# A change to a kernel

A Trainium2 kernel in Tile for eight cores. Each change is traced through the code before it is run; then its result is given, and at the end why.

## The inputs

From the reference program:

~~~python
kernel_name = 'mk_flamingo_gated_d1_seqx_r4_180e52'
~~~

The reference program's inputs, by name, type and shape, before any split over the cores:

~~~text
x: bfloat16 [8, 512, 256]
ctx_768: bfloat16 [8, 512, 192]
g_xattn: bfloat16 [1]
g_ffn: bfloat16 [1]
L0_xattn_Wq: bfloat16 [256, 256]
L0_xattn_Wk: bfloat16 [256, 192]
L0_xattn_Wv: bfloat16 [256, 192]
L0_xattn_Wo: bfloat16 [256, 256]
L0_xattn_bo: bfloat16 [256]
L0_ffn_router_ln_scale: bfloat16 [256]
L0_ffn_router_ln_bias: bfloat16 [256]
L0_ffn_router_w: bfloat16 [8, 256]
L0_ffn_router_b: bfloat16 [8]
L0_ffn_expert_ln_scale: bfloat16 [8, 256]
L0_ffn_expert_ln_bias: bfloat16 [8, 256]
L0_ffn_w1: bfloat16 [8, 1024, 256]
L0_ffn_b1: bfloat16 [8, 1024]
L0_ffn_w2: bfloat16 [8, 256, 1024]
L0_ffn_b2: bfloat16 [8, 256]
~~~

## The kernel

This version passes the check below. Parts that the changes do not touch are left out, as marked.

~~~python
import contextlib
import concourse.bass as bass
import concourse.tile as tile
from concourse import mybir
from concourse.libnrt import PhysicalAddress, logical_to_physical_core_id
from concourse.replica_groups import get_dma_mask_from_physical
ACT = mybir.ActivationFunctionType
ALU = mybir.AluOpType
AX = mybir.AxisListType
BF = mybir.dt.bfloat16
F16 = mybir.dt.float16
F32 = mybir.dt.float32
I32 = mybir.dt.int32
U32 = mybir.dt.uint32
ENG = mybir.EngineType
PSUM = bass.MemoryType.PSUM
GROUPS = [list(range(8))]
S8 = ("core_a", "core_b", "hbm")
def input_shard_spec():
    return {
        "x": (S8, None, None),
        "ctx_768": (S8, None, None),
        "L0_ffn_expert_ln_scale": (S8, None),
        "L0_ffn_expert_ln_bias": (S8, None),
        "L0_ffn_w1": (S8, None, None),
        "L0_ffn_b1": (S8, None),
        "L0_ffn_w2": (S8, None, None),
        "L0_ffn_b2": (S8, None),
    }
def kernel(tc, ins, outs):
    nc = tc.nc
    out = outs[0][:]
    ins = {k: a[:] for k, a in ins.items()}
    v, g, s, pe, sp = nc.vector, nc.gpsimd, nc.scalar, nc.tensor, nc.sync
    with (
        tc.tile_pool(name="const", bufs=1) as cp,
        tc.tile_pool(name="work", bufs=1) as wp,
        tc.tile_pool(name="wt", bufs=1) as wtp,
    ):
        x_sb = cp.tile([128, 4, 256], BF, name="x_sb")
        ctx_sb = cp.tile([128, 4, 192], BF, name="ctx_sb")
        wq_sb = cp.tile([128, 2, 256], BF, name="wq_sb")
        wk_sb = cp.tile([128, 2, 192], BF, name="wk_sb")
        wv_sb = cp.tile([128, 2, 192], BF, name="wv_sb")
        wo_sb = cp.tile([128, 2, 256], BF, name="wo_sb")
        w1_sb = cp.tile([128, 8, 256], BF, name="w1_sb")
        w2_sb = cp.tile([128, 2, 1024], BF, name="w2_sb")
        ident = cp.tile([128, 128], BF, name="ident")
        nident = cp.tile([128, 128], BF, name="nident")
        tri = cp.tile([128, 128], BF, name="tri")
        ones = cp.tile([128, 128], BF, name="ones")
        zz = cp.tile([128, 512], BF, name="zz")
        mhalf = cp.tile([128, 4], F32, name="mhalf")
        vec = cp.tile([14, 128], BF, name="vec")
        vecr = cp.tile([6, 128], BF, name="vecr")
        g2 = cp.tile([128, 2], BF, name="g2")
        bo_sb = cp.tile([1, 256], BF, name="bo_sb")
        rw_sb = cp.tile([8, 256], BF, name="rw_sb")
        rb_bc = cp.tile([128, 8], BF, name="rb_bc")
        iota = cp.tile([128, 1025], F16, name="iota")
        iota32 = cp.tile([128, 1025], I32, name="iota32")
        ap = tc.alloc_tile_pool(name="attn", bufs=1)
        vaug = ap.tile([128, 4, 4, 65], BF, name="vaug")
        kT = [ap.tile([128, 512], BF, name=f"kT{p}") for p in range(2)]
        qT = [ap.tile([128, 512], BF, name=f"qT{h}") for h in range(4)]
        mine1 = wtp.tile([128, 2062], BF, name="mine1")
        mine2 = wtp.tile([128, 2048], BF, name="mine2")
        wall1 = wtp.tile([128, 8, 2062], BF, name="wall1")
        wall2 = wtp.tile([128, 8, 2048], BF, name="wall2")
        yes = [wp.tile([128, 2, 512], BF, name=f"ye{j}") for j in range(2)]
        rec = [nc.dram_tensor(f"slot_records{j}", [1024, 2], F32)[:] for j in range(8)]
        manual = contextlib.ExitStack()
        manual.enter_context(tc.manual_schedule(engines={ENG.PE, ENG.Activation, ENG.DVE, ENG.Pool, ENG.SP}))
# ... lines 74 to 102 left out
        class Norm:
            def __init__(self, src, eps, one_plus, name):
                self.src, self.eps, self.op = src, eps, one_plus
                self.st = wp.tile([128, 4, 6], F32, name=name + "_st")
                self.mv = wp.tile([128, 4, 2], F32, name=name + "_mv")
                self.ve = wp.tile([128, 4], F32, name=name + "_ve")
                self.rs = wp.tile([128, 4], F32, name=name + "_rs")
                self.mr = wp.tile([128, 4], F32, name=name + "_mr")
            def stats(self, j):
                p = slice(2 * j, 2 * j + 2)
                for i in (2 * j, 2 * j + 1):
                    v.bn_stats(out=self.st[:, i, :], in_=self.src(i))
                for i in (2 * j, 2 * j + 1):
                    v.bn_aggr(out=self.mv[:, i, :], in_=self.st[:, i, :])
                v.tensor_scalar(out=self.ve[:, p], in0=self.mv[:, p, 1], scalar1=self.op, scalar2=self.eps, op0=ALU.mult, op1=ALU.add)
                g.tensor_tensor(out=self.rs[:, p], in0=self.ve[:, p], in1=mhalf[:, p], op=ALU.pow)
        with (
            tc.tile_pool(name="ps_x1", bufs=2, space=PSUM) as ps_x1,
            tc.tile_pool(name="ps_b", bufs=3, space=PSUM) as ps_b,
            tc.tile_pool(name="ps_c", bufs=3, space=PSUM) as ps_c,
        ):
            def B():
                return ps_b.tile([128, 512], F32, name="pb")
            def C():
                return ps_c.tile([128, 512], F32, name="pc")
            def as_bf(t):
                return t[:].bitcast(BF)
            def transpose_pair(src, dst, j, alloc=C):
                t = as_bf(alloc())
                for k in range(2):
                    for i in range(2):
                        pe.transpose(t[:, k * 256 + i * 128 : k * 256 + (i + 1) * 128], src[:, 2 * j + i, k * 128 : (k + 1) * 128], ident[:])
                v.tensor_copy(dst[:, :, j * 256 : (j + 1) * 256], t[:, 0:512].rearrange("p (k t) -> p k t", k=2))
            def sq_weight(src, name, copy, alloc=C):
                w = ap.tile([128, 2, 256], BF, name=name)
                t = as_bf(alloc())
                for k in range(2):
                    for e in range(2):
                        pe.transpose(t[:, (k * 2 + e) * 128 : (k * 2 + e + 1) * 128], src[:, e, k * 128 : (k + 1) * 128], ident[:])
                copy(w[:].rearrange("p k e -> p (k e)"), t[:, 0:512])
                return w
            def kv_weight(src, name, copy):
                w = ap.tile([96, 2, 256], BF, name=name)
                t = as_bf(C())
                for k in range(2):
                    for e in range(2):
                        pe.transpose(t[0:96, (k * 2 + e) * 128 : (k * 2 + e + 1) * 128], src[:, e, k * 96 : (k + 1) * 96], ident[:])
                copy(w[:].rearrange("p k e -> p (k e)"), t[0:96, 0:512])
                return w
            def warm(n, t):
                for _ in range(n):
                    pe.matmul(t[:], lhsT=zz[:, 0:128], rhs=zz[:], start=True, stop=True)
            def own_w1(k, copy):
                t = as_bf(C())
                for h in range(8):
                    pe.transpose(t[:, h * 128 : (h + 1) * 128], w1_sb[:, h, k * 128 : (k + 1) * 128], ident[:])
                copy(mine1[:, k * 1024 : (k + 1) * 1024], t)
            def pair_mm(p, wT, xT):
                m = B()
                for k in range(2):
                    pe.matmul(m[:], lhsT=wT[:, k, p * 128 : (p + 1) * 128], rhs=xT[:, k, :], start=k == 0, stop=k == 1)
                return m
            def head_copy(copy, dst, m, h):
                o = h % 2 * 64
                copy(dst[h][o : o + 64, :], m[o : o + 64, :])
            early = B()
            warm(6, early)
            xn = ap.tile([128, 4, 256], BF, name="xn")
            n1 = Norm(lambda i: x_sb[:, i, :], 1e-5, 1.0, "ln1")
            n1.stats(0)
            n1.stats(1)
            for off, src in ((0, ins["L0_ffn_router_ln_scale"]), (2, ins["L0_ffn_router_ln_bias"]), (4, ins["L0_xattn_bo"])):
                g.dma_start(vecr[off : off + 2, :], src.rearrange("(r c) -> r c", c=128))
            cT = ap.tile([96, 2, 512], BF, name="cT")
            t = as_bf(C())
            for k in range(2):
                for i in range(4):
                    pe.transpose(t[0:96, k * 512 + i * 128 : k * 512 + (i + 1) * 128], ctx_sb[:, i, k * 96 : (k + 1) * 96], ident[:])
            for k in range(2):
                s.copy(cT[:, k, :], t[0:96, k * 512 : (k + 1) * 512])
            wkT = kv_weight(wk_sb, "wkT", s.copy)
            wqT = sq_weight(wq_sb, "wqT", s.copy)
            for i in range(4):
                v.tensor_scalar(out=xn[:, i, :], in0=x_sb[:, i, :], scalar1=n1.mv[:, i, 0:1], scalar2=n1.rs[:, i : i + 1], op0=ALU.subtract, op1=ALU.mult)
            x1 = wp.tile([128, 4, 256], F32, name="x1")
            xp1 = [ps_x1.tile([128, 512], F32, name="px") for _ in range(2)]
            for j in range(2):
                pe.matmul(xp1[j][:], lhsT=ident[:], rhs=x_sb[:, 2 * j : 2 * j + 2, :], start=True, stop=True)
            xT = ap.tile([128, 2, 512], BF, name="xT")
            transpose_pair(xn, xT, 0)
            transpose_pair(xn, xT, 1)
            tokid = cp.tile([128, 4], I32, name="tokid")
            bot = ap.tile([128, 256], BF, name="bot")
            coll = contextlib.ExitStack()
            cc = coll.enter_context(tc.collective(replica_groups=GROUPS, shared_outs=[wall1[:], wall2[:]], sems=2))
            tg = cp.tile([128, 2], F32, name="tg")
            on = ap.tile([128, 4, 4, 64], BF, name="on")
            onv = on[:].rearrange("p i h d -> p i (h d)")
            oT = ap.tile([128, 2, 512], BF, name="oT")
            pT = [ap.tile([128, 4, 512], BF, name=f"pT{h}") for h in range(4)]
            rs = wp.tile([128, 4, 4], F32, name="rs")
            def probs(h, kt):
                sc = B()
                pe.matmul(sc[:], lhsT=kT[h // 2][:, kt * 128 : (kt + 1) * 128], rhs=qT[h][:], start=True, stop=True)
                s.activation(pT[h][:, kt, :], sc[:], ACT.Exp, scale=0.125)
            def probs_half(h, kt, j):
                sc = B()
                for u in range(2):
                    pe.matmul(sc[:, u * 256 : (u + 1) * 256], lhsT=kT[h // 2][:, (kt + u) * 128 : (kt + u + 1) * 128], rhs=qT[h][:, j * 256 : (j + 1) * 256], start=True, stop=True)
                s.activation(pT[h][:, kt : kt + 2, j * 256 : (j + 1) * 256], sc[:].rearrange("p (u t) -> p u t", u=2), ACT.Exp, scale=0.125)
            os = {}
            def values(h, lo=0, hi=4):
                o = os[h, lo] = C()
                for i in range(lo, hi):
                    for kt in range(4):
                        pe.matmul(o[:, i * 65 : (i + 1) * 65], lhsT=pT[h][:, kt, i * 128 : (i + 1) * 128], rhs=vaug[:, kt, h, :], start=kt == 0, stop=kt == 3)
            def normalise(h, lo=0, hi=4):
                n = hi - lo
                ov = os[h, lo][:, lo * 65 : hi * 65].rearrange("p (i d) -> p i d", i=n)
                v.reciprocal(rs[:, h, lo:hi], ov[:, :, 64])
                v.scalar_tensor_tensor(out=on[:, lo:hi, h, :], in0=ov[:, :, 0:64], scalar=tg[:, 0:1], in1=rs[:, h, lo:hi].unsqueeze(2).to_broadcast([128, n, 64]), op0=ALU.mult, op1=ALU.mult)
            def heads_to_rows(k, lo=0, hi=4):
                t = as_bf(C())
                for i in range(lo, hi):
                    pe.transpose(t[:, i * 128 : (i + 1) * 128], onv[:, i, k * 128 : (k + 1) * 128], ident[:])
                v.tensor_copy(oT[:, k, lo * 128 : hi * 128], t[:, lo * 128 : hi * 128])
            def own_w2(hh, copy):
                t = as_bf(C())
                for h in range(4):
                    for k in range(2):
                        pe.transpose(t[:, (h * 2 + k) * 128 : (h * 2 + k + 1) * 128], w2_sb[:, k, (hh * 4 + h) * 128 : (hh * 4 + h + 1) * 128], ident[:])
                copy(mine2[:, hh * 1024 : (hh + 1) * 1024], t)
            def project_v(i):
                m = C()
                for j in range(2):
                    for k in range(2):
                        pe.matmul(m[:, j * 256 : (j + 1) * 256], lhsT=cT[:, k, (i + j) * 128 : (i + j + 1) * 128], rhs=wvT[:, k, :], start=k == 0, stop=k == 1)
                v.tensor_copy(vaug[:, i : i + 2, :, 0:64], m[:].rearrange("p (j h d) -> p j h d", j=2, h=4))
            def x1_of(i):
                return xp1[i // 2][:, (i % 2) * 256 : (i % 2 + 1) * 256]
            def project_bias():
                for j in range(2):
                    pe.matmul(xp1[j][:], lhsT=ones[:], rhs=bot[:].unsqueeze(1).to_broadcast([128, 2, 256]), start=False, stop=True, skip_group_check=True)
            def project_o(k, j):
                for i in (2 * j, 2 * j + 1):
                    pe.matmul(x1_of(i), lhsT=oT[:, k, i * 128 : (i + 1) * 128], rhs=woT[:, k, :], start=False, stop=True, skip_group_check=True)
            def router_bias():
                for k in range(2):
                    pe.matmul(lps[0][:, 0:32].rearrange("p (i e) -> p i e", i=4), lhsT=bob[:, k : k + 1].to_broadcast([128, 128]), rhs=rwc[:, k : k + 1, :].to_broadcast([128, 4, 8]), start=k == 0, stop=True, skip_group_check=True)
            def router_o(k, j):
                for i in (2 * j, 2 * j + 1):
                    pe.matmul(lps[0][:, i * 8 : (i + 1) * 8], lhsT=oT[:, k, i * 128 : (i + 1) * 128], rhs=wor[:, k, :], start=False, stop=True, skip_group_check=True)
            mk = [pair_mm(0, wkT, cT)]
            s.copy(kT[0][:], mk[0][:])
            mq = [pair_mm(0, wqT, xT)]
            head_copy(s.copy, qT, mq[0], 0)
            head_copy(v.tensor_copy, qT, mq[0], 1)
            own_w1(0, v.tensor_copy)
            probs(0, 0)
            probs(0, 1)
            own_w1(1, v.tensor_copy)
            t = as_bf(C())
            pe.transpose(t[:, 0:14], vec[:], ident[0:14, 0:14])
            v.tensor_copy(mine1[:, 2048:2062], t[:, 0:14])
            i1 = cc.remote_dma_broadcast_einops(wall1[:], mine1[:], remote_sem=cc.sems[0], repeat="R p f -> S p R f")
            g.memset(vaug[:, :, :, 64], 1.0)
            probs(0, 2)
            mk.append(pair_mm(1, wkT, cT))
            v.tensor_copy(kT[1][:], mk[1][:])
            probs(0, 3)
            mq.append(pair_mm(1, wqT, xT))
            head_copy(v.tensor_copy, qT, mq[1], 2)
            head_copy(v.tensor_copy, qT, mq[1], 3)
            s.activation(tg[:], g2[:], ACT.Tanh)
            probs(1, 0)
            wvT = kv_weight(wv_sb, "wvT", v.tensor_copy)
            probs(1, 1)
            v.memset(ones[:], 1.0)
            v.memset(tri[:], 0.0)
            g.affine_select(out=tri[:], in_=tri[:], compare_op=ALU.is_ge, fill=1.0, base=0, pattern=[[-1, 128]], channel_multiplier=1)
            project_v(0)
            probs(1, 2)
            project_v(2)
            probs(1, 3)
            rps = as_bf(C())
            for k in range(2):
                pe.transpose(rps[:, k * 8 : (k + 1) * 8], rw_sb[:, k * 128 : (k + 1) * 128], ident[0:8, 0:8])
            pe.transpose(rps[:, 16:22], vecr[:], ident[0:6, 0:6])
            rv = cp.tile([128, 22], F32, name="rv")
            rwm = cp.tile([128, 2, 8], F32, name="rwm")
            rvb = cp.tile([128, 22], BF, name="rvb")
            rwb = cp.tile([128, 2, 8], BF, name="rwb")
            bob = cp.tile([128, 2], BF, name="bob")
            std1 = wp.tile([128, 4], F32, name="std1")
# ... lines 297 to 301 left out
            g.tensor_scalar(out=bob[:], in0=rv[:, 20:22], scalar1=tg[:, 0:1], scalar2=None, op0=ALU.mult)
            g.tensor_tensor(out=std1[:], in0=n1.ve[:], in1=n1.rs[:], op=ALU.mult)
            g.memset(bot[:], 0.0)
            g.tensor_scalar(out=bot[0:1, :], in0=bo_sb[:], scalar1=tg[0:1, 0:1], scalar2=None, op0=ALU.mult)
            g.iota(iota32[:], pattern=[[1, 1025]], base=0, channel_multiplier=0)
            g.tensor_copy(iota[:], iota32[:])
            g.iota(tokid[:], pattern=[[128, 4]], base=0, channel_multiplier=1)
            for a in yes:
                g.memset(a[:], 0.0)
            probs(2, 0)
            values(0)
            normalise(0)
            probs(2, 1)
            woT = sq_weight(wo_sb, "woT", v.tensor_copy)
            probs(2, 2)
            values(1)
            normalise(1)
            probs(2, 3)
            rwc = cp.tile([128, 2, 8], BF, name="rwc")
            wor = cp.tile([128, 2, 8], BF, name="wor")
            rb = cp.tile([128, 8], F32, name="rb")
            lgx = wp.tile([128, 4, 8], F32, name="lgx")
# ... lines 324 to 340 left out
            v.tensor_copy(wor[:].rearrange("p k e -> p (k e)"), wop[:, 0:16])
            v.tensor_tensor(out=lgx[:], in0=wop[:, 16:48].rearrange("p (i e) -> p i e", i=4), in1=std1[:].unsqueeze(2).to_broadcast([128, 4, 8]), op=ALU.mult)
            probs_half(3, 0, 1)
            values(2)
            normalise(2)
            probs_half(3, 2, 1)
            wtmp = wp.tile([128, 1], F32, name="wtmp")
            s.activation(wtmp[:], pT[3][:, 3, 511:512], ACT.Gelu)
            project_bias()
            lps = [B()]
            router_bias()
            values(3, 0, 2)
            normalise(3, 0, 2)
            for j in range(2):
                project_o(0, j)
                router_o(0, j)
            values(3, 2, 4)
            heads_to_rows(1, 0, 2)
            normalise(3, 2, 4)
            project_o(1, 0)
            router_o(1, 0)
            heads_to_rows(1, 2, 4)
            project_o(1, 1)
            router_o(1, 1)
            own_w2(0, s.copy)
            own_w2(1, s.copy)
            i2 = cc.remote_dma_broadcast_einops(wall2[:], mine2[:], remote_sem=cc.sems[1], repeat="R p f -> S p R f")
            idle = B()
            warm(6, idle)
            z = wp.tile([128, 4, 256], BF, name="z")
            n2 = Norm(x1_of, 1e-5 * 1e-6, 1.0 + 1e-6, "ln2")
            raw = wp.tile([128, 4, 8], F32, name="raw")
            lg = wp.tile([128, 4, 8], F32, name="lg")
            m8 = wp.tile([128, 4, 8], F32, name="m8")
            ix = wp.tile([128, 4, 8], U32, name="ix")
            ixf = wp.tile([128, 4, 2], F32, name="ixf")
            eq = wp.tile([128, 2, 4, 8], BF, name="eq")
            mask = wp.tile([128, 4, 8], BF, name="mask")
            dl = wp.tile([128, 4], F32, name="dl")
            th = wp.tile([128, 4], F32, name="th")
            ci = wp.tile([1, 17], I32, name="ci")
            cnt = wp.tile([128, 8], F32, name="cnt")
            base = wp.tile([128, 9], F32, name="base")
            q1 = wp.tile([128, 4, 8], F32, name="q1")
            pos = wp.tile([128, 4, 8], F32, name="pos")
            ok = wp.tile([128, 16], F32, name="ok")
            okb = wp.tile([128, 16], BF, name="okb")
            okm = wp.tile([128, 1], BF, name="okm")
            def apply(j):
                for i in (2 * j, 2 * j + 1):
                    v.scalar_tensor_tensor(out=n2.mr[:, i : i + 1], in0=n2.mv[:, i, 0:1], scalar=-1.0, in1=n2.rs[:, i : i + 1], op0=ALU.mult, op1=ALU.mult)
                for i in (2 * j, 2 * j + 1):
                    s.activation(z[:, i, :], x1_of(i), ACT.Identity, scale=n2.rs[:, i : i + 1], bias=n2.mr[:, i : i + 1])
            def logits(j):
                p = slice(2 * j, 2 * j + 2)
                v.tensor_tensor(out=raw[:, p, :], in0=lps[0][:, j * 16 : j * 16 + 16].rearrange("p (i e) -> p i e", i=2), in1=lgx[:, p, :], op=ALU.add)
            def top2(j):
                p, tiles = slice(2 * j, 2 * j + 2), (2 * j, 2 * j + 1)
                for i in tiles:
                    v.scalar_tensor_tensor(out=lg[:, i, :], in0=raw[:, i, :], scalar=n2.rs[:, i : i + 1], in1=rb[:], op0=ALU.mult, op1=ALU.add)
                for i in tiles:
                    v.max(m8[:, i, :], lg[:, i, :])
                for i in tiles:
                    v.max_index(ix[:, i, :], m8[:, i, :], lg[:, i, :])
                v.tensor_copy(ixf[:, p, :], ix[:, p, 0:2])
                for r in range(2):
                    v.tensor_tensor(out=eq[:, r, p], in0=iota[:, 0:8].unsqueeze(1).to_broadcast([128, 2, 8]), in1=ixf[:, p, r : r + 1].to_broadcast([128, 2, 8]), op=ALU.is_equal)
                v.tensor_tensor(out=mask[:, p, :], in0=eq[:, 0, p], in1=eq[:, 1, p], op=ALU.add)
            def gates():
                v.tensor_tensor(out=dl[:], in0=m8[:, :, 1], in1=m8[:, :, 0], op=ALU.subtract)
                s.activation(th[:], dl[:], ACT.Tanh, scale=0.5)
            def keep_x1():
                for j in range(2):
                    s.copy(x1[:, 2 * j : 2 * j + 2, :].rearrange("p i d -> p (i d)"), xp1[j][:])
            def counts():
                cps = C()
                pps = C()
                for i in range(4):
                    pe.matmul(cps[:, 0:8], lhsT=ones[:], rhs=mask[:, i, :], start=i == 0, stop=i == 3)
                pe.matmul(cps[:, 8:9], lhsT=ones[:], rhs=okm[:], start=True, stop=True)
                pe.matmul(pps[:, 0:32], lhsT=tri[:], rhs=mask[:].rearrange("p i e -> p (i e)"), start=True, stop=True)
                for i in range(3):
                    n = 3 - i
                    pe.matmul(pps[:, (i + 1) * 8 : 32].rearrange("p (i e) -> p i e", e=8), lhsT=ones[:], rhs=mask[:, i : i + 1, :].to_broadcast([128, n, 8]), start=False, stop=True, skip_group_check=True)
                v.tensor_scalar(out=ci[:, 0:9], in0=cps[0:1, 0:9], scalar1=1.0, scalar2=None, op0=ALU.max)
                v.scalar_tensor_tensor(out=q1[:], in0=pps[:, 0:32].rearrange("p (i e) -> p i e", e=8), scalar=1.0, in1=mask[:], op0=ALU.add, op1=ALU.mult)
                v.tensor_copy(cnt[:], cps[:, 0:8])
                v.memset(base[:, 0:1], 0.0)
                v.tensor_tensor_scan(out=base[:, 1:9], data0=ones[:, 0:8], data1=cnt[:], initial=0.0, op0=ALU.mult, op1=ALU.add)
                v.tensor_copy(ci[:, 9:17], base[0:1, 0:8])
                v.tensor_copy(pos[:].rearrange("p i e -> p (i e)"), pps[:, 0:32])
            n2.stats(0)
            logits(0)
            n2.stats(1)
            logits(1)
            rsv = rs[:].rearrange("p h i -> p (h i)")
            g.tensor_scalar(out=ok[:], in0=rsv, scalar1=2.0**-60, scalar2=None, op0=ALU.is_ge)
            g.tensor_scalar(out=okb[:], in0=rsv, scalar1=2.0**60, scalar2=None, op0=ALU.is_le)
            g.tensor_tensor(out=okb[:], in0=ok[:], in1=okb[:], op=ALU.mult)
            top2(0)
            apply(0)
            top2(1)
            v.tensor_reduce(out=okm[:], in_=okb[:], axis=AX.X, op=ALU.min)
            apply(1)
            gates()
            keep_x1()
            counts()
            warm(6, idle)
            cc.wait_inc(cc.sems[0], i1, acquire=[wall1[:]])
            cc.wait_inc(cc.sems[1], i2, acquire=[wall2[:]])
            coll.close()
            flag = nc.values_load(ci[0:1, 8:9], engines=[ENG.PE, ENG.Activation, ENG.DVE, ENG.Pool], min_val=1, max_val=128,
                                  skip_runtime_bounds_check_because="a count of 128 partitions, at least 1")
            with tc.If(flag < 128):
                negmax = wp.tile([128, 512], BF, name="negmax")
                mx = wp.tile([128, 4], BF, name="mx")
                v.memset(negmax[:], 0.0)
                v.memset(nident[:], 0.0)
                g.affine_select(out=nident[:], in_=nident[:], compare_op=ALU.not_equal, fill=-1.0, base=0, pattern=[[-1, 128]], channel_multiplier=1)
                for h in range(4):
                    for i in range(4):
# ... lines 462 to 475 left out
                xp1[:] = [ps_x1.tile([128, 512], F32, name="px") for _ in range(2)]
# ... lines 477 to 481 left out
                for k in range(2):
                    heads_to_rows(k)
                    for j in range(2):
                        project_o(k, j)
                        router_o(k, j)
                for j in range(2):
                    n2.stats(j)
                    logits(j)
                    top2(j)
                    apply(j)
                gates()
                keep_x1()
                counts()
                s.activation(wtmp[:], pT[3][:, 3, 511:512], ACT.Gelu)
        ap.release()
        nv = {}
        def load_counts(a, b):
            _, vals = nc.values_load_multi_w_load_instructions(
                ci[0:1, a:b], engines=[ENG.PE, ENG.Activation, ENG.DVE], min_val=1, max_val=512,
                skip_runtime_bounds_check_because="a count of 512 tokens, at least 1")
            for e, val in zip(range(a, b), vals):
                for q in (v, pe, s):
                    q.move_shape([q.shape_register(e)], [[(1, val)]])
        pgT = wp.tile([128, 8, 512], BF, name="pgT")
        yT = wp.tile([128, 2, 1536], BF, name="yT")
        y = wp.tile([128, 8, 256], BF, name="y")
        every = [wp.tile([128, 8, 256], BF, name=f"every{i}") for i in range(4)]
        wv32 = wp.tile([128, 8, 14], F32, name="wv32")
        slot = wp.tile([128, 2, 4], F32, name="slot")
        with (
            tc.tile_pool(name="hid", bufs=2, reuse_waits="tile") as hp,
            tc.tile_pool(name="sel", bufs=3, reuse_waits="tile") as selp,
            tc.tile_pool(name="ps_x", bufs=2, space=PSUM, reuse_waits="tile") as ps_x,
            tc.tile_pool(name="ps_h", bufs=3, space=PSUM, reuse_waits="tile") as ps_h,
            tc.tile_pool(name="ps_y", bufs=2, space=PSUM, reuse_waits="tile") as ps_y,
            tc.tile_pool(name="ps_g", bufs=1, space=PSUM, reuse_waits="tile") as ps_g,
        ):
            P, xg, hid, xp, yp = {}, {}, {}, {}, {}
            def dyn(q, ap_, e):
                return ap_.shape_from_register(q.shape_register(e))
            def select(e):
                P[e] = selp.tile([128, 4, 512], BF, name="P")
                for i in range(4):
                    v.tensor_scalar(out=dyn(v, P[e][:, i, :], e), in0=dyn(v, iota[:, 1:513], e), scalar1=q1[:, i, e : e + 1], scalar2=None, op0=ALU.is_equal)
            def dispatch(e, k, i):
                if i == 0:
                    xp[e, k] = ps_x.tile([128, 512], F32, name="xp")
                pe.matmul(dyn(pe, xp[e, k][:], e), lhsT=z[:, i, k * 128 : (k + 1) * 128], rhs=dyn(pe, P[e][:, i, :], e), start=i == 0, stop=i == 3)
            def gathered(e, k):
                if k == 0:
                    xg[e] = selp.tile([128, 2, 512], BF, name="xg")
                v.tensor_scalar(out=dyn(v, xg[e][:, k, :], e), in0=dyn(v, xp[e, k][:], e), scalar1=wv32[:, e, 8 + k : 9 + k], scalar2=wv32[:, e, 10 + k : 11 + k], op0=ALU.mult, op1=ALU.add)
            def first(e, h):
                if h == 0:
                    hid[e] = hp.tile([128, 8, 512], BF, name="hT")
                m = ps_h.tile([128, 512], F32, name="hp")
                for k in range(2):
                    pe.matmul(dyn(pe, m[:], e), lhsT=wall1[:, e, k * 1024 + h * 128 : k * 1024 + (h + 1) * 128], rhs=dyn(pe, xg[e][:, k, :], e), start=k == 0, stop=k == 1)
                s.activation(dyn(s, hid[e][:, h, :], e), dyn(s, m[:], e), ACT.Gelu, bias=wv32[:, e, h : h + 1])
            def second(e, k, h):
                if h == 0:
                    yp[e, k] = ps_y.tile([128, 512], F32, name="yp")
                pe.matmul(dyn(pe, yp[e, k][:], e), lhsT=wall2[:, e, h * 256 + k * 128 : h * 256 + (k + 1) * 128], rhs=dyn(pe, hid[e][:, h, :], e), start=h == 0, stop=h == 7)
            def biased(e, k):
                v.tensor_scalar(out=dyn(v, yes[e % 2][:, k, :], e), in0=dyn(v, yp[e, k][:], e), scalar1=wv32[:, e, 12 + k : 13 + k], scalar2=None, op0=ALU.add)
            def pack(e, k):
                v.tensor_copy(yT[:, k, bass.ds(bv[e], 512)], yes[e % 2][:, k, :])
            pay = wp.tile([128, 2, 4, 2], F32, name="pay")
            slotu = wp.tile([128, 2, 4], U32, name="slotu")
            sg = wp.tile([128, 8, 2], F32, name="sg")
            sg8 = wp.tile([128, 8, 8, 2], F32, name="sg8")
            def record_slots():
                pb = wp.tile([128, 4, 8], F32, name="pb")
                t8 = wp.tile([128, 2, 4, 8], F32, name="t8")
                v.tensor_tensor(out=pb[:], in0=pos[:], in1=base[:, 0:8].unsqueeze(1).to_broadcast([128, 4, 8]), op=ALU.add)
                v.tensor_tensor(out=t8[:], in0=pb[:].unsqueeze(1).to_broadcast([128, 2, 4, 8]), in1=eq[:], op=ALU.mult)
                v.tensor_reduce(out=slot[:], in_=t8[:], axis=AX.X, op=ALU.add)
                v.tensor_copy(slotu[:], slot[:])
                for r in range(2):
                    g.tensor_copy(pay[:, r, :, 0], tokid[:])
                    v.tensor_scalar(out=pay[:, r, :, 1], in0=th[:], scalar1=0.5 if r else -0.5, scalar2=0.5, op0=ALU.mult, op1=ALU.add)
                for r in range(2):
                    for i in range(4):
                        g.indirect_dma_start(rec[r * 4 + i], bass.IndirectOffsetOnAxis(ap=slotu[:, r, i : i + 1], axis=0), pay[:, r, i, :], None)
                for j, t in enumerate(rec):
                    sp.dma_start(sg8[:, j], t.rearrange("(c p) w -> p c w", p=128))
            def gather_records():
                v.tensor_reduce(out=sg[:], in_=sg8[:].rearrange("p j c w -> p c w j"), axis=AX.X, op=ALU.add)
            def combine_cols(c):
                v.tensor_scalar(out=pgT[:, c, :], in0=iota[:, 0:512], scalar1=sg[:, c, 0:1], scalar2=sg[:, c, 1:2], op0=ALU.is_equal, op1=ALU.mult)
            load_counts(0, 1)
            select(0)
            load_counts(1, 3)
            for k in range(2):
                for i in range(4):
                    dispatch(0, k, i)
            v.tensor_copy(wv32[:], wall1[:, :, 2048:2062])
            gathered(0, 0)
            gathered(0, 1)
            select(1)
            load_counts(3, 4)
            for e in range(8):
                if e == 0:
                    select(2)
                    record_slots()
                if e < 5:
                    select(e + 3)
                for h in range(8):
                    first(e, h)
                    k = h // 4
# ... lines 592 to 596 left out
                    else:
                        for i in range(2):
                            dispatch(1 + k, h % 4 // 2, h % 2 * 2 + i)
                    if e == 7 and h == 3:
                        gather_records()
                        for c in range(8):
                            combine_cols(c)
                    if h % 4 == 3:
                        if e > 0:
                            biased(e - 1, k)
                            if e < 6:
                                gathered(e + 2, k)
                        else:
                            gathered(1 + k, 0)
                            gathered(1 + k, 1)
                if e > 0:
                    for k in range(2):
                        pack(e - 1, k)
                if e == 0:
                    load_counts(4, 6)
                    _, bv = nc.values_load_multi_w_load_instructions(
                        ci[0:1, 9:17], engines=[ENG.DVE], min_val=0, max_val=1024,
                        skip_runtime_bounds_check_because="a prefix sum of counts that add up to 1024")
                if e == 1:
                    load_counts(6, 8)
            for k in range(2):
                for h in range(8):
                    second(7, k, h)
                biased(7, k)
                pack(7, k)
        res = wp.tile([128, 4, 256], BF, name="res")
        with (
            tc.tile_pool(name="ps_ty", bufs=4, space=PSUM, reuse_waits="tile") as ps_ty,
            tc.tile_pool(name="ps_o", bufs=4, space=PSUM, reuse_waits="tile") as ps_o,
        ):
            op = [ps_o.tile([128, 256], F32, name="op") for _ in range(4)]
            def rows_of(k):
                for p in range(2):
                    t = as_bf(ps_ty.tile([128, 512], F32, name="ty"))
                    for c in range(4):
                        pe.transpose(t[:, c * 128 : (c + 1) * 128], yT[:, k, (p * 4 + c) * 128 : (p * 4 + c + 1) * 128], ident[:])
                    (s.copy if p else v.tensor_copy)(y[:, p * 4 : p * 4 + 4, k * 128 : (k + 1) * 128], t[:, 0:512].rearrange("p (c d) -> p c d", c=4))
            def combine(i, lo, hi):
                for c in range(8):
                    pe.matmul(op[i][:, lo:hi], lhsT=pgT[:, c, i * 128 : (i + 1) * 128], rhs=y[:, c, lo:hi], start=c == 0, stop=c == 7)
                if hi == 256:
                    v.scalar_tensor_tensor(out=res[:, i, :], in0=op[i][:], scalar=tg[:, 1:2], in1=x1[:, i, :], op0=ALU.mult, op1=ALU.add)
# ... lines 644 to 653 left out
            with tc.collective(replica_groups=GROUPS, shared_outs=[t[:] for t in every], sems=4) as cc:
                for arm in tc.SwitchCoreId([ENG.Pool, ENG.SP], n=128):
# ... lines 656 to 664 left out
                    else:
                        cc.wait_entry_barrier(synchronizes=[t[:] for t in every])
                        for i in range(4):
                            sp.dma_start(by_tile[i][:, 0, :], res[:, i, :])
                            cc.wait_inc(cc.sems[i], sum(m.bit_count() for m in masks), acquire=[every[i][:]])
                            sp.dma_start(by_tile[i][:, 1:8, :], every[i][:, 1:8, :])
~~~

## The check

Each version is built for the chip and then run in the instruction-level simulator with its race detector on. The run must end, and the outputs must be finite and agree with the reference within bounds. A version can fail by a data race, a semaphore race, a deadlock, NaN or inf, wrong values, a read of memory that it has not written, or a refusal by the build. The simulator fills memory that was never written with NaN and refuses most reads of bytes that still belong to an earlier tile. Tile gives a tile its slot at its first write; tiles of one tag take their slots in the order in which the code first writes them, while other ready work may be reordered; a deadlock over slots is found when the kernel is built. The race detector takes semaphore waits and drains, with what follows from them, as order. Queue order serves between TensorE's matmuls and transposes, except in the row-tile case below; on another engine it does not order a compute instruction's write after an earlier compute instruction's read, whatever the distance. It also counts as data races, when nothing orders them, two engines on one PSUM bank and 32-partition quadrant, reads included; two matmuls from different row tiles of one tiling mode into one bank and quadrant; and two Pool instructions in which different Q7 cores both read or both write the same 16 partitions, the cores being counted from each operand's start partition. A wait on an engine's compute instruction covers its earlier compute instructions. Most reads of SBUF or PSUM bytes last written under another tensor's name are refused, padding included.

## Change 1, to the kernel above

~~~diff
--- before.py
+++ after.py
@@ -157,8 +157,8 @@
                 for h in range(8):
                     pe.transpose(t[:, h * 128 : (h + 1) * 128], w1_sb[:, h, k * 128 : (k + 1) * 128], ident[:])
                 copy(mine1[:, k * 1024 : (k + 1) * 1024], t)
-            def pair_mm(p, wT, xT):
-                m = B()
+            def pair_mm(p, wT, xT, alloc):
+                m = alloc()
                 for k in range(2):
                     pe.matmul(m[:], lhsT=wT[:, k, p * 128 : (p + 1) * 128], rhs=xT[:, k, :], start=k == 0, stop=k == 1)
                 return m
@@ -166,7 +166,11 @@
                 o = h % 2 * 64
                 copy(dst[h][o : o + 64, :], m[o : o + 64, :])
             early = B()
-            warm(6, early)
+            warm(4, early)
+            x1 = wp.tile([128, 4, 256], F32, name="x1")
+            xp1 = [ps_x1.tile([128, 512], F32, name="px") for _ in range(2)]
+            for j in range(2):
+                pe.matmul(xp1[j][:], lhsT=ident[:], rhs=x_sb[:, 2 * j : 2 * j + 2, :], start=True, stop=True)
             xn = ap.tile([128, 4, 256], BF, name="xn")
             n1 = Norm(lambda i: x_sb[:, i, :], 1e-5, 1.0, "ln1")
             n1.stats(0)
@@ -181,13 +185,9 @@
             for k in range(2):
                 s.copy(cT[:, k, :], t[0:96, k * 512 : (k + 1) * 512])
             wkT = kv_weight(wk_sb, "wkT", s.copy)
-            wqT = sq_weight(wq_sb, "wqT", s.copy)
+            wqT = sq_weight(wq_sb, "wqT", s.copy, B)
             for i in range(4):
                 v.tensor_scalar(out=xn[:, i, :], in0=x_sb[:, i, :], scalar1=n1.mv[:, i, 0:1], scalar2=n1.rs[:, i : i + 1], op0=ALU.subtract, op1=ALU.mult)
-            x1 = wp.tile([128, 4, 256], F32, name="x1")
-            xp1 = [ps_x1.tile([128, 512], F32, name="px") for _ in range(2)]
-            for j in range(2):
-                pe.matmul(xp1[j][:], lhsT=ident[:], rhs=x_sb[:, 2 * j : 2 * j + 2, :], start=True, stop=True)
             xT = ap.tile([128, 2, 512], BF, name="xT")
             transpose_pair(xn, xT, 0)
             transpose_pair(xn, xT, 1)
@@ -211,8 +211,8 @@
                     pe.matmul(sc[:, u * 256 : (u + 1) * 256], lhsT=kT[h // 2][:, (kt + u) * 128 : (kt + u + 1) * 128], rhs=qT[h][:, j * 256 : (j + 1) * 256], start=True, stop=True)
                 s.activation(pT[h][:, kt : kt + 2, j * 256 : (j + 1) * 256], sc[:].rearrange("p (u t) -> p u t", u=2), ACT.Exp, scale=0.125)
             os = {}
-            def values(h, lo=0, hi=4):
-                o = os[h, lo] = C()
+            def values(h, lo=0, hi=4, alloc=C):
+                o = os[h, lo] = alloc()
                 for i in range(lo, hi):
                     for kt in range(4):
                         pe.matmul(o[:, i * 65 : (i + 1) * 65], lhsT=pT[h][:, kt, i * 128 : (i + 1) * 128], rhs=vaug[:, kt, h, :], start=kt == 0, stop=kt == 3)
@@ -252,38 +252,41 @@
             def router_o(k, j):
                 for i in (2 * j, 2 * j + 1):
                     pe.matmul(lps[0][:, i * 8 : (i + 1) * 8], lhsT=oT[:, k, i * 128 : (i + 1) * 128], rhs=wor[:, k, :], start=False, stop=True, skip_group_check=True)
-            mk = [pair_mm(0, wkT, cT)]
+            mk = [pair_mm(0, wkT, cT, B)]
             s.copy(kT[0][:], mk[0][:])
-            mq = [pair_mm(0, wqT, xT)]
+            mq = [pair_mm(0, wqT, xT, B)]
             head_copy(s.copy, qT, mq[0], 0)
+            own_w1(0, v.tensor_copy)
             head_copy(v.tensor_copy, qT, mq[0], 1)
-            own_w1(0, v.tensor_copy)
             probs(0, 0)
-            probs(0, 1)
             own_w1(1, v.tensor_copy)
             t = as_bf(C())
             pe.transpose(t[:, 0:14], vec[:], ident[0:14, 0:14])
             v.tensor_copy(mine1[:, 2048:2062], t[:, 0:14])
             i1 = cc.remote_dma_broadcast_einops(wall1[:], mine1[:], remote_sem=cc.sems[0], repeat="R p f -> S p R f")
             g.memset(vaug[:, :, :, 64], 1.0)
+            probs(0, 1)
+            mk.append(pair_mm(1, wkT, cT, C))
+            v.tensor_copy(kT[1][:], mk[1][:])
             probs(0, 2)
-            mk.append(pair_mm(1, wkT, cT))
-            v.tensor_copy(kT[1][:], mk[1][:])
+            mq.append(pair_mm(1, wqT, xT, C))
+            head_copy(v.tensor_copy, qT, mq[1], 2)
             probs(0, 3)
-            mq.append(pair_mm(1, wqT, xT))
-            head_copy(v.tensor_copy, qT, mq[1], 2)
-            head_copy(v.tensor_copy, qT, mq[1], 3)
+            own_w2(0, v.tensor_copy)
             s.activation(tg[:], g2[:], ACT.Tanh)
             probs(1, 0)
             wvT = kv_weight(wv_sb, "wvT", v.tensor_copy)
+            head_copy(s.copy, qT, mq[1], 3)
             probs(1, 1)
+            own_w2(1, s.copy)
+            i2 = cc.remote_dma_broadcast_einops(wall2[:], mine2[:], remote_sem=cc.sems[1], repeat="R p f -> S p R f")
             v.memset(ones[:], 1.0)
             v.memset(tri[:], 0.0)
             g.affine_select(out=tri[:], in_=tri[:], compare_op=ALU.is_ge, fill=1.0, base=0, pattern=[[-1, 128]], channel_multiplier=1)
+            probs(1, 2)
             project_v(0)
-            probs(1, 2)
+            probs(1, 3)
             project_v(2)
-            probs(1, 3)
             rps = as_bf(C())
             for k in range(2):
                 pe.transpose(rps[:, k * 8 : (k + 1) * 8], rw_sb[:, k * 128 : (k + 1) * 128], ident[0:8, 0:8])
@@ -309,9 +312,9 @@
             for a in yes:
                 g.memset(a[:], 0.0)
             probs(2, 0)
+            probs(2, 1)
             values(0)
             normalise(0)
-            probs(2, 1)
             woT = sq_weight(wo_sb, "woT", v.tensor_copy)
             probs(2, 2)
             values(1)
@@ -346,25 +349,23 @@
             probs_half(3, 2, 1)
             wtmp = wp.tile([128, 1], F32, name="wtmp")
             s.activation(wtmp[:], pT[3][:, 3, 511:512], ACT.Gelu)
+            lps = [B()]
+            values(3, 0, 2, B)
+            normalise(3, 0, 2)
             project_bias()
-            lps = [B()]
-            router_bias()
-            values(3, 0, 2)
-            normalise(3, 0, 2)
+            values(3, 2, 4, B)
+            normalise(3, 2, 4)
             for j in range(2):
                 project_o(0, j)
+            heads_to_rows(1, 0, 2)
+            heads_to_rows(1, 2, 4)
+            router_bias()
+            for j in range(2):
                 router_o(0, j)
-            values(3, 2, 4)
-            heads_to_rows(1, 0, 2)
-            normalise(3, 2, 4)
-            project_o(1, 0)
-            router_o(1, 0)
-            heads_to_rows(1, 2, 4)
-            project_o(1, 1)
-            router_o(1, 1)
-            own_w2(0, s.copy)
-            own_w2(1, s.copy)
-            i2 = cc.remote_dma_broadcast_einops(wall2[:], mine2[:], remote_sem=cc.sems[1], repeat="R p f -> S p R f")
+            for j in range(2):
+                project_o(1, j)
+            for j in range(2):
+                router_o(1, j)
             idle = B()
             warm(6, idle)
             z = wp.tile([128, 4, 256], BF, name="z")
@@ -378,7 +379,8 @@
             mask = wp.tile([128, 4, 8], BF, name="mask")
             dl = wp.tile([128, 4], F32, name="dl")
             th = wp.tile([128, 4], F32, name="th")
-            ci = wp.tile([1, 17], I32, name="ci")
+            ci = wp.tile([1, 16], I32, name="ci")
+            good = wp.tile([1, 1], I32, name="good")
             cnt = wp.tile([128, 8], F32, name="cnt")
             base = wp.tile([128, 9], F32, name="base")
             q1 = wp.tile([128, 4, 8], F32, name="q1")
@@ -387,8 +389,8 @@
             okb = wp.tile([128, 16], BF, name="okb")
             okm = wp.tile([128, 1], BF, name="okm")
             def apply(j):
-                for i in (2 * j, 2 * j + 1):
-                    v.scalar_tensor_tensor(out=n2.mr[:, i : i + 1], in0=n2.mv[:, i, 0:1], scalar=-1.0, in1=n2.rs[:, i : i + 1], op0=ALU.mult, op1=ALU.mult)
+                p = slice(2 * j, 2 * j + 2)
+                v.scalar_tensor_tensor(out=n2.mr[:, p], in0=n2.mv[:, p, 0], scalar=-1.0, in1=n2.rs[:, p], op0=ALU.mult, op1=ALU.mult)
                 for i in (2 * j, 2 * j + 1):
                     s.activation(z[:, i, :], x1_of(i), ACT.Identity, scale=n2.rs[:, i : i + 1], bias=n2.mr[:, i : i + 1])
             def logits(j):
@@ -406,9 +408,6 @@
                 for r in range(2):
                     v.tensor_tensor(out=eq[:, r, p], in0=iota[:, 0:8].unsqueeze(1).to_broadcast([128, 2, 8]), in1=ixf[:, p, r : r + 1].to_broadcast([128, 2, 8]), op=ALU.is_equal)
                 v.tensor_tensor(out=mask[:, p, :], in0=eq[:, 0, p], in1=eq[:, 1, p], op=ALU.add)
-            def gates():
-                v.tensor_tensor(out=dl[:], in0=m8[:, :, 1], in1=m8[:, :, 0], op=ALU.subtract)
-                s.activation(th[:], dl[:], ACT.Tanh, scale=0.5)
             def keep_x1():
                 for j in range(2):
                     s.copy(x1[:, 2 * j : 2 * j + 2, :].rearrange("p i d -> p (i d)"), xp1[j][:])
@@ -417,39 +416,38 @@
                 pps = C()
                 for i in range(4):
                     pe.matmul(cps[:, 0:8], lhsT=ones[:], rhs=mask[:, i, :], start=i == 0, stop=i == 3)
-                pe.matmul(cps[:, 8:9], lhsT=ones[:], rhs=okm[:], start=True, stop=True)
                 pe.matmul(pps[:, 0:32], lhsT=tri[:], rhs=mask[:].rearrange("p i e -> p (i e)"), start=True, stop=True)
                 for i in range(3):
                     n = 3 - i
                     pe.matmul(pps[:, (i + 1) * 8 : 32].rearrange("p (i e) -> p i e", e=8), lhsT=ones[:], rhs=mask[:, i : i + 1, :].to_broadcast([128, n, 8]), start=False, stop=True, skip_group_check=True)
-                v.tensor_scalar(out=ci[:, 0:9], in0=cps[0:1, 0:9], scalar1=1.0, scalar2=None, op0=ALU.max)
+                v.tensor_scalar(out=ci[:, 0:8], in0=cps[0:1, 0:8], scalar1=1.0, scalar2=None, op0=ALU.max)
                 v.scalar_tensor_tensor(out=q1[:], in0=pps[:, 0:32].rearrange("p (i e) -> p i e", e=8), scalar=1.0, in1=mask[:], op0=ALU.add, op1=ALU.mult)
                 v.tensor_copy(cnt[:], cps[:, 0:8])
                 v.memset(base[:, 0:1], 0.0)
                 v.tensor_tensor_scan(out=base[:, 1:9], data0=ones[:, 0:8], data1=cnt[:], initial=0.0, op0=ALU.mult, op1=ALU.add)
-                v.tensor_copy(ci[:, 9:17], base[0:1, 0:8])
+                v.tensor_copy(ci[:, 8:16], base[0:1, 0:8])
                 v.tensor_copy(pos[:].rearrange("p i e -> p (i e)"), pps[:, 0:32])
-            n2.stats(0)
-            logits(0)
-            n2.stats(1)
-            logits(1)
+                v.tensor_tensor(out=dl[:], in0=m8[:, :, 1], in1=m8[:, :, 0], op=ALU.subtract)
+                s.activation(th[:], dl[:], ACT.Tanh, scale=0.5)
             rsv = rs[:].rearrange("p h i -> p (h i)")
             g.tensor_scalar(out=ok[:], in0=rsv, scalar1=2.0**-60, scalar2=None, op0=ALU.is_ge)
             g.tensor_scalar(out=okb[:], in0=rsv, scalar1=2.0**60, scalar2=None, op0=ALU.is_le)
             g.tensor_tensor(out=okb[:], in0=ok[:], in1=okb[:], op=ALU.mult)
+            n2.stats(0)
+            n2.stats(1)
+            v.tensor_reduce(out=okm[:], in_=okb[:], axis=AX.X, op=ALU.min)
+            okp = C()
+            pe.matmul(okp[:, 0:1], lhsT=ones[:], rhs=okm[:], start=True, stop=True)
+            warm(3, idle)
+            logits(0)
+            logits(1)
+            v.tensor_scalar(out=good[:], in0=okp[0:1, 0:1], scalar1=1.0, scalar2=None, op0=ALU.max)
+            apply(0)
             top2(0)
-            apply(0)
+            apply(1)
             top2(1)
-            v.tensor_reduce(out=okm[:], in_=okb[:], axis=AX.X, op=ALU.min)
-            apply(1)
-            gates()
             keep_x1()
-            counts()
-            warm(6, idle)
-            cc.wait_inc(cc.sems[0], i1, acquire=[wall1[:]])
-            cc.wait_inc(cc.sems[1], i2, acquire=[wall2[:]])
-            coll.close()
-            flag = nc.values_load(ci[0:1, 8:9], engines=[ENG.PE, ENG.Activation, ENG.DVE, ENG.Pool], min_val=1, max_val=128,
+            flag = nc.values_load(good[0:1, 0:1], engines=[ENG.PE, ENG.Activation, ENG.DVE, ENG.Pool], min_val=1, max_val=128,
                                   skip_runtime_bounds_check_because="a count of 128 partitions, at least 1")
             with tc.If(flag < 128):
                 negmax = wp.tile([128, 512], BF, name="negmax")
@@ -487,12 +485,15 @@
                 for j in range(2):
                     n2.stats(j)
                     logits(j)
+                    apply(j)
                     top2(j)
-                    apply(j)
-                gates()
                 keep_x1()
-                counts()
                 s.activation(wtmp[:], pT[3][:, 3, 511:512], ACT.Gelu)
+            counts()
+            warm(3, C())
+            cc.wait_inc(cc.sems[0], i1, acquire=[wall1[:]])
+            cc.wait_inc(cc.sems[1], i2, acquire=[wall2[:]])
+            coll.close()
         ap.release()
         nv = {}
         def load_counts(a, b):
@@ -571,21 +572,16 @@
                 v.tensor_scalar(out=pgT[:, c, :], in0=iota[:, 0:512], scalar1=sg[:, c, 0:1], scalar2=sg[:, c, 1:2], op0=ALU.is_equal, op1=ALU.mult)
             load_counts(0, 1)
             select(0)
-            load_counts(1, 3)
+            v.tensor_copy(wv32[:], wall1[:, :, 2048:2062])
+            load_counts(1, 4)
+            select(1)
             for k in range(2):
                 for i in range(4):
                     dispatch(0, k, i)
-            v.tensor_copy(wv32[:], wall1[:, :, 2048:2062])
             gathered(0, 0)
             gathered(0, 1)
-            select(1)
-            load_counts(3, 4)
+            select(2)
             for e in range(8):
-                if e == 0:
-                    select(2)
-                    record_slots()
-                if e < 5:
-                    select(e + 3)
                 for h in range(8):
                     first(e, h)
                     k = h // 4
@@ -597,10 +593,10 @@
                     else:
                         for i in range(2):
                             dispatch(1 + k, h % 4 // 2, h % 2 * 2 + i)
-                    if e == 7 and h == 3:
-                        gather_records()
-                        for c in range(8):
-                            combine_cols(c)
+                    if 5 <= e < 7 and h % 2:
+                        if e == 5 and h == 1:
+                            gather_records()
+                        combine_cols((e - 5) * 4 + h // 2)
                     if h % 4 == 3:
                         if e > 0:
                             biased(e - 1, k)
@@ -609,16 +605,19 @@
                         else:
                             gathered(1 + k, 0)
                             gathered(1 + k, 1)
+                            if k == 0:
+                                select(3)
+                                record_slots()
+                    if h == 0 and 0 < e < 5:
+                        select(e + 3)
                 if e > 0:
                     for k in range(2):
                         pack(e - 1, k)
                 if e == 0:
-                    load_counts(4, 6)
+                    load_counts(4, 8)
                     _, bv = nc.values_load_multi_w_load_instructions(
-                        ci[0:1, 9:17], engines=[ENG.DVE], min_val=0, max_val=1024,
+                        ci[0:1, 8:16], engines=[ENG.DVE], min_val=0, max_val=1024,
                         skip_runtime_bounds_check_because="a prefix sum of counts that add up to 1024")
-                if e == 1:
-                    load_counts(6, 8)
             for k in range(2):
                 for h in range(8):
                     second(7, k, h)
~~~

### Trace

**Step 1. Hunks in order.**
- `pair_mm` takes `alloc`.
- `warm(4, early)`; the `xp1` matmuls move up, and tag `px` now writes before the C tiles.
- `wqT` transposes go to a B bank; `values` takes `alloc`.
- Projections: `mk[1]` and `mq[1]` go to C, `qT[3]` is copied by ACT, `own_w2` and `i2` move up, and `probs`/`project_v` are reshuffled.
- `probs(2, 1)` moves before `values(0)`.
- Tail of attention: `values(3, ...)` go to B; `project_bias`, `router_bias`, `project_o` and `router_o` are reordered.
- `ci` shrinks to 16 and `good` is new; `apply` is vectorised; `gates` folds into `counts`.
- `okp` is a new C bank; `counts`, both `wait_inc` and `coll.close()` go after the `If`.
- FFN: `load_counts` groups become 0, 1–3, 4–7; `select`, `record_slots` and `combine_cols` move.

**Step 2. B tiles at the start.** Three banks. First writes: `early`, the `wqT` transposes, `mk[0]`, `mq[0]`, then `sc` of `probs(0, 0)`. `mq[0]` needs `early` free; its only users are the four warm matmuls, already issued on PE. `probs(0, 0)` needs the `wqT` bank, freed by `s.copy`, which stands before `s.copy(kT[0]...)` on ACT. `probs(0, 1)` takes `mk[0]`'s bank after that copy. `probs(0, 2)` may take `mq[0]`'s after `head_copy(v.tensor_copy, qT, mq[0], 1)`; on DVE that stands behind `own_w1(0)`, whose transposes PE issues earlier than `probs(0, 0)`. No cycle.

**Step 3. C tiles at the start.** Three banks, if they come free in this order: ctx 0, wkT 1, xT pair 2, pair 0, own_w1(0) 1, own_w1(1) 2, vec 0, `mk[1]` 1, `mq[1]` 2, own_w2(0) 0, wvT 1, own_w2(1) 2. Could own_w2(1) wait on itself? On bank 2 it needs `mq[1]` released, whose last reader is `head_copy(s.copy, qT, mq[1], 3)`. ACT order is Exp(1,0), that copy, Exp(1,1), own_w2(1)'s copy; PE order is probs(1,0), wvT, probs(1,1), own_w2(1). The copy stands ahead of everything that needs it. DVE and ACT both read the bank of `mq[1]`; Tile orders same-bank pairs of two engines. `qT[3]` is first read in head 3, later than its copy.

**Step 4. `i2` early.** It needs `mine2` halves from DVE and ACT. If the send holds Pool, does something before own_w2(1) need a later Pool instruction? Later on Pool are `affine_select` for `tri`, `bob`, `std1`, `bot`, `iota`, `tokid`. The earlier PE, ACT and DVE work reads `ident`, `n1.rs`, `w2_sb`, `cT` and `kT`/`qT`, none of them made there. `own_w2` is defined above its new call, and its bank holds 8 x 128 bf16 = 2 KiB. Each semaphore keeps its single sender: `sems[0]` with `i1`, `sems[1]` with `i2`. Nothing writes `mine2` afterwards.

**Step 5. Accumulation in `xp1`.** The `start=True` matmuls move earlier; `project_bias` and `project_o` still use `start=False` afterwards, in the same banks. None is issued into `xp1` between: both `px` banks stay with these tiles. All 256 columns of each tile half get their bits from the identity matmul.

**Step 6. Last head and router.** `lps = [B()]` now precedes two B tiles but is written after them. First writes: values(3,0,2), values(3,2,4), `router_bias`, `idle`. The first two take banks freed by the Exps; `lps` takes the third; `idle` needs the first, released by `normalise(3, 0, 2)`, which waits only on its own values. `os[3, 0]` and `os[3, 2]` are separate keys. `values(3, 2, 4)` reads tokens 256–511, written by `probs_half(3, 0, 1)` and `(3, 2, 1)`, both above. `heads_to_rows(1, ...)` now follows both normalises, so `on` for heads 2 and 3 is complete. `router_bias` clears with k=0, and every `router_o` comes after it. The k=0 rows of `oT` lie in left-out lines that the old order needed earlier still.

**Step 7. The flag.** `good` has one writer: `v.tensor_scalar(out=good[:], in0=okp[0:1, 0:1], ...)`. `okp` is ones times `okm`: 128 if every partition is in range. `okm` reduces `okb`, from three Pool instructions on `rs`, filled by four heads' normalises. PE waits for DVE's reduce, DVE for Pool's `okb`, issued before `n2.stats`; no loop. `warm(3, idle)` is another bank. The one-vector `apply` has shapes [128,2] in all three operands, and the columns of `p` match the two old ones; `n2.rs` is awaited from Pool.

**Step 8. The `If` and what follows.** `counts()` now runs once on both paths. It reads `mask`, `m8`, `ones`, `tri`; the first two are written before the `If` on every path and rewritten inside when taken. `th` is made there from `m8`, so removed `gates()` leaves nothing unwritten. `cps`, `pps` and the warm tile are three C tiles; `okp`'s last reader is `good`, before the `If`. After the `If` nothing printed reads `xp1` or `lps`. Does an open collective around the `If` break it? Its body has no printed use of `cc`, and both waits come after unconditionally. The kernel's end already has `tc.SwitchCoreId` inside a `tc.collective`; that is a hint rather than a rule, and the Trainium skill does not say more. Lines 462–475 and 477–481 are left out.

**Step 9. Indices of `ci`.** Counts in 0:8 and bases in 8:16 are written in `counts`; `load_counts` reaches 0:8 and `bv` reads `ci[0:1, 8:16]`. These agree. `max(…, 1.0)` keeps min 1.

**Step 10. FFN selects.** Registers 0, then 1–3, are set before `select(1)` and `select(2)`; `select(3)` in e=0 after h=3 uses register 3. 4–7 are loaded at the end of e=0, and `select(4)` runs at e=1, h=0. `P` has 3 slots: P[3] needs P[0], finished by the prologue dispatches; P[4] needs P[1], dispatched in e=0 with k=0; P[7] at e=4 needs P[4], whose dispatch the unseen lines 592–596 place; `gathered(e + 2, k)` puts it at e=2. P[3] is first wanted by that pattern in e=1, after its write. `xg` needs `wv32`, copied after `acquire=[wall1[:]]`. In the prologue DVE runs select(1) before gathered(0,0); P[1] has a free slot, so PE is not blocked.

**Step 11. Records.** `record_slots` still runs in e=0, reading `pos`, `base`, `eq`, `th` from above. `gather_records` at e=5, h=1 precedes the first column. Columns: e=5 gives h 1,3,5,7 → 0..3; e=6 gives 4..7. All eight are written once, before `combine`. `sg8` is loaded in e=0's code, and Tile waits for those DMAs.

**Step 12. Weighing.** Slot orders, accumulation flags, indices and first writes all close. The riskiest new access is own_w2(1)'s bank behind `mq[1]`, closed by `head_copy(s.copy, qT, mq[1], 3)` standing before `probs(1, 1)`. The remaining doubt is the `If` inside the open collective, with its hidden body. The forecast is that this version passes.

Verdict before the run: it passes the check (chance of passing: 77 in 100).

### Result

The version passed the check.

## Why change 1 passed

A near version deadlocked:

~~~text
concourse.bass_interp.DeadlockException: Deadlock detected!
Tile pb_685 (needed by I-677, BassTileConditionalBlock from kernel.py::452) is waiting for a slot of tag 'pb' (without tag= or offset=, a tile's tag is its name) of pool 'ps_b' (bufs=3); only 1 of that tag's slots is held (by pb_588), but this control-flow block can't start until as many are free as its body uses.
If the tiles on a line above must be live at the same time, raise bufs= for their tag or give some of them another tag.
Core 0, ins I-979, InstMatmult from kernel.py::418 deadlocked waiting for instruction I-953, InstTensorTensor from kernel.py::410 to complete in instruction I-979
[cut]
~~~

From that version to this one:

~~~diff
--- before.py
+++ after.py
@@ -491,5 +491,5 @@
                 s.activation(wtmp[:], pT[3][:, 3, 511:512], ACT.Gelu)
             counts()
-            warm(3, idle)
+            warm(3, C())
             cc.wait_inc(cc.sems[0], i1, acquire=[wall1[:]])
             cc.wait_inc(cc.sems[1], i2, acquire=[wall2[:]])
~~~

The riskiest place is the slot demand at `with tc.If(flag < 128):`. By the message, a control-flow block cannot start until as many slots of a tag are free as its body uses. Tag `pb` has `bufs=3`. One held slot was enough to block it, so the body uses all 3; the lines that show every such use are left out.

The near version issued `warm(3, idle)` after the block. `idle = B()` is first written before it by `warm(6, idle)`, so its slot stayed held across the block: the message counts only one held slot, so the holder `pb_588` is `idle`, and the `warm` argument is all that differs. The block I-677 waited for a slot that only a later instruction would free. Matmul I-979, likely the one in `counts()` that reads `mask`, waited for I-953, likely the `mask` write in the block's `top2`.

`warm(3, C())` prevents this. The last use of `idle` is now the `warm(3, idle)` beside `okp`, ahead of the block, so its `pb` slot can come free. The replacement tile has tag `pc`, is first written after the block, and joins `cps` and `pps` in three slots.

In the earlier passing kernel, `warm(6, idle)` after `counts()` also stood before the block.

On a chip. No chip run of this version is shown, and a pass in the simulator leaves that open.

The trace in hindsight. Step 8 came nearest: it put the warm tile after the block among three `C` tiles, but did not ask which `pb` slots were held when the block starts, so step 12's "Slot orders" close without that count. It ranked the `mq[1]` bank as riskiest; the near version's run points to `idle`. The pass settles step 8's doubt on the open collective: `cc.wait_inc` only declares a count and holds no engine, and later uses of `wall1` and `wall2` wait for it. Steps 6, 8 and 10 leaned on left-out lines: the k=0 rows of `oT`, the block's body, and the dispatches for later experts. The pass gives no sign of a fault there.

To carry over. When work moves from before a Tile conditional block to after it, check which tiles that the block's body does not use are written before the block and used again after it, and whether the other slots of their tags are still as many as the block's body uses.
